# A change to a kernel

A Trainium2 kernel in Tile. Each change is traced through the code before it is run; then its result is given, and at the end why.

## The inputs

The reference program's inputs, by name, type and shape:

~~~text
x: float32 [1875, 256]
src: int32 [31875]
dst: int32 [31875]
edge_attr_32: float32 [31875, 32]
edge_type_8: int32 [31875]
edge_weight: float32 [31875]
L0_gnn_W1: float32 [4, 256, 256]
L0_gnn_b1: float32 [4, 256]
L0_gnn_W2: float32 [4, 256, 256]
L0_gnn_b2: float32 [4, 256]
L0_gnn_eW: float32 [4, 32, 256]
L0_gnn_eb: float32 [4, 256]
L0_gnn_eps: float32 [4]
L0_gnn_gamma: float32 [4, 256]
L0_gnn_beta: float32 [4, 256]
L0_ffn_attention_mask: float32 [8, 1, 1, 256]
L0_ffn_wr: float32 [256, 1]
L0_ffn_br: float32 [1]
L0_ffn_w1: float32 [256, 1024]
L0_ffn_b1: float32 [1024]
L0_ffn_w2: float32 [1024, 256]
L0_ffn_b2: float32 [256]
L1_gnn_W: float32 [8, 256, 256]
L1_gnn_attn_src: float32 [8, 32]
L1_gnn_attn_dst: float32 [8, 32]
L1_ffn_gate_w: float32 [256, 8]
L1_ffn_gate_b: float32 [8]
L1_ffn_w1: float32 [8, 256, 1024]
L1_ffn_b1: float32 [8, 1024]
L1_ffn_w2: float32 [8, 1024, 256]
L1_ffn_b2: float32 [8, 256]
L2_gnn_W1: float32 [256, 256]
L2_gnn_b1: float32 [256]
L2_gnn_W2: float32 [256, 256]
L2_gnn_b2: float32 [256]
L2_ffn_Wr: float32 [256, 8]
L2_ffn_br: float32 [8]
L2_ffn_ln_g: float32 [8, 256]
L2_ffn_ln_b: float32 [8, 256]
L2_ffn_W1: float32 [8, 256, 1024]
L2_ffn_b1: float32 [8, 1024]
L2_ffn_W2: float32 [8, 1024, 256]
L2_ffn_b2: float32 [8, 256]
L3_gnn_W: float32 [256, 256]
L3_gnn_b: float32 [256]
L3_ffn_gate_w: float32 [256, 16]
L3_ffn_gate_b: float32 [16]
L3_ffn_w1: float32 [16, 256, 512]
L3_ffn_b1: float32 [16, 512]
L3_ffn_w2: float32 [16, 512, 256]
L3_ffn_b2: float32 [16, 256]
L3_ffn_gamma: float32 [256]
L3_ffn_beta: float32 [256]
~~~

## The kernel

This version passes the check below. Parts that the changes do not touch are left out, as marked.

~~~python
from contextlib import ExitStack
import numpy as np
import concourse.bass as bass
import concourse.tile as tile
from concourse import mybir
from concourse._compat import with_exitstack
F32 = mybir.dt.float32
I32 = mybir.dt.int32
BF16 = mybir.dt.bfloat16
AF = mybir.ActivationFunctionType
ALU = mybir.AluOpType
AX = mybir.AxisListType
PSUM = bass.MemoryType.PSUM
DRAM = bass.MemoryType.DRAM
P = 128
N = 1875
NT = 15
NP = NT * P
# ... lines 19 to 21 left out
D = 256
KD = D // P
ED = 32
# ... lines 25 to 35 left out
WT = 18
WLAST = 12
WIN = [WT] * (NT - 1) + [WLAST]
WCOL = sum(WIN)
WG = 7
GN = 16
GT = 3
NG = NP // GN
GP = P // GN
GCOL = NG * GT
# ... lines 46 to 49 left out
def bcast(ap, n):
    return bass.AP(tensor=ap.tensor, offset=ap.offset, ap=[[0, P], [1, n]])
def by_tile(ap):
    return ap.rearrange("(t p) d -> p t d", p=P)
class Net:
    def __init__(self, ctx, tc, a, out):
        self.tc, self.nc, self.a, self.out = tc, tc.nc, a, out
        self.const = ctx.enter_context(tc.tile_pool(name="const", bufs=1))
        self.dram = ctx.enter_context(tc.tile_pool(name="dram", bufs=1, space=DRAM))
# ... lines 59 to 75 left out
        self.before = const.tile([P, P], F32, name="before")
        nc.vector.tensor_scalar(self.before, jp, 0.0, None, op0=ALU.is_lt)
# ... lines 78 to 112 left out
    def plan(self):
# ... lines 114 to 119 left out
        ) as ps:
# ... lines 121 to 126 left out
            rows = sb.tile([half, 2, 5, P], F32, name="rows")
            for h in range(2):
                for i0, n in ((2, 1), (0, 2), (3, 2)):
# ... lines 130 to 133 left out
                    nc.scalar.copy(rows[:, h, i0:i0 + n, :], t)
                nc.sync.dma_start(
                    self.lin.rearrange("i (h k p) -> h k i p", h=2, p=P)[h], rows[:, h])
# ... lines 137 to 141 left out
            long = sb.tile([P, ET - GT], F32, name="long")
            nc.vector.tensor_tensor(long, grp[:, GT:], grp[:, :ET - GT], ALU.is_equal)
# ... lines 144 to 149 left out
            nc.vector.tensor_tensor(fell, rows[:, :, 2, 0:P - 1], rows[:, :, 2, 1:P], ALU.is_gt)
# ... lines 151 to 160 left out
            nc.vector.tensor_scalar(n[:, NT - 1:NT], st[:, NT - 1:NT], -1.0,
                                    float(E + P * (WT - WLAST)), op0=ALU.mult, op1=ALU.add)
            most = sb.tile([1, 5], F32, name="most")
            nc.vector.tensor_reduce(most[:, 0:1], n, AX.X, ALU.max)
            nc.vector.tensor_scalar(most[:, 0:1], most[:, 0:1], float(P * WT), None, op0=ALU.is_le)
# ... lines 166 to 169 left out
            nc.vector.tensor_scalar(self.starts[:, 0:NT - 1], st[:, 0:NT - 1], float(EP - P * WT),
# ... lines 171 to 173 left out
    def windows(self):
        nc, tc, a = self.nc, self.tc, self.a
        one = self.wpool
# ... lines 177 to 188 left out
        ) as ps:
            first = sb.tile([P, NT, WT], F32, name="firstnode")
            nc.gpsimd.iota(first, pattern=[[P, NT], [0, WT]], base=0, channel_multiplier=0,
# ... lines 192 to 195 left out
            for t in range(NT):
                starts.append(nc.values_load(
                    self.starts[0:1, t:t + 1], engines=[mybir.EngineType.SP], min_val=0,
                    max_val=EP - P * WIN[t],
                    skip_runtime_bounds_check_because="counts of edges, held to the range"))
            for ts in groups:
                n = sum(WIN[t] for t in ts)
                c0 = ts[0] * WT
                w = sb.tile([n, 7, P], F32, name=f"rows{ts[0]}")
                for t in ts:
                    r = (t - ts[0]) * WT
                    nc.sync.dma_start(
                        w[r:r + WIN[t], 0:5, :],
                        self.lin[:, bass.ds(starts[t], P * WIN[t])].rearrange(
# ... lines 210 to 215 left out
                cs = slice(c0, c0 + n)
# ... lines 217 to 226 left out
    def group_rows(self, one, sb, ps):
# ... lines 228 to 232 left out
        for j in range(GP):
            lt = sb.tile([P, WCOL], F32, name="g_lt", bufs=2)
            nc.vector.tensor_scalar(lt, self.wdst, float(j * GN), None, op0=ALU.is_lt)
            n = (NT - 1) * WT
            nc.vector.tensor_reduce(less[:, :NT - 1, j:j + 1],
                                    lt[:, :n].rearrange("p (t j) -> p t j", j=WT), AX.X, ALU.add)
            nc.vector.tensor_reduce(less[:, NT - 1, j:j + 1], lt[:, n:], AX.X, ALU.add)
        pc = ps.tile([P, 2, GN * NT], F32, name="padj").rearrange("p i n -> p (i n)")[:, :NG]
        nc.tensor.matmul(pc, self.ones, less.rearrange("p t g -> p (t g)"), start=True, stop=True)
        at = sb.tile([1, NT, GP], F32, name="g_at")
        nc.vector.tensor_copy(at, self.starts[0:1, 0:NT, None].to_broadcast([1, NT, GP]))
        nc.vector.tensor_tensor(at, at, pc[0:1, :].rearrange("p (t g) -> p t g", g=GP), ALU.add)
        start = one.tile([1, NG], I32, name="g_start")
        nc.vector.tensor_scalar(start, at.rearrange("p t g -> p (t g)"), float(EP - GT * P), None,
                                op0=ALU.min)
        self.grows = []
        step = NG // 3
        n = step * GT
        for q in range(3):
            w = one.tile([n, 3, P], F32, name=f"g_rows{q}")
            for g in range(step):
                v = nc.values_load(start[0:1, q * step + g:q * step + g + 1],
                                   engines=[mybir.EngineType.SP], min_val=0, max_val=EP - GT * P,
                                   skip_runtime_bounds_check_because="counts of edges, held to the range")
                self.later(nc.sync.dma_start(
                    w[g * GT:(g + 1) * GT, :, :],
                    self.lin[0:5:2, bass.ds(v, GT * P)].rearrange("i (u p) -> u i p", p=P)))
            self.grows.append(w)
    def group_columns(self, q, sb, ps):
        nc = self.nc
        n = NG // 3 * GT
        w = self.grows[q]
        first = sb.tile([P, NG // 3, GT], F32, name="g_first")
        self.later(nc.gpsimd.iota(first, pattern=[[GN, NG // 3], [0, GT]], base=q * GN * (NG // 3),
                                  channel_multiplier=0, allow_small_or_imprecise_dtypes=True))
        cs = slice(q * n, (q + 1) * n)
        src = sb.tile([P, n], I32, name="g_src")
        high = sb.tile([P, n], I32, name="g_high")
        highf = sb.tile([P, n], F32, name="g_highf")
        for i in range(3):
            pt = ps.tile([P, 2, GN * NT], F32, name="padj").rearrange("p i n -> p (i n)")[:, :n]
            nc.tensor.transpose(pt, w[:, i, :], self.ident[:n, :n])
            if i == 0:
                nc.vector.tensor_copy(src, pt)
                nc.vector.tensor_scalar(high, src, P.bit_length() - 1, None,
                                        op0=ALU.logical_shift_right)
                nc.vector.tensor_copy(highf, high)
                nc.vector.scalar_tensor_tensor(self.grow[:, cs], highf, -float(P), pt,
                                               op0=ALU.mult, op1=ALU.add)
            elif i == 1:
                nc.vector.tensor_tensor(self.gcol[:, cs], pt, first.rearrange("p g u -> p (g u)"),
                                        ALU.subtract)
                nc.vector.scalar_tensor_tensor(self.gcol[:, cs], self.gcol[:, cs], float(NT),
                                               highf, op0=ALU.mult, op1=ALU.add)
            else:
                nc.vector.tensor_copy(self.gwt[:, cs], pt)
    def adjacency(self, pools):
        nc, pin = self.nc, self.later
        for pair in range(NG // 2):
            t, q = divmod(2 * pair, GP)
            if q == 0:
                self.adj_stage = pools["st"].tile([P, NT, P], F32, name="adj")
            pa = pools["ad"].tile([P, 2, GN * NT], F32, name="padj")
            for i in range(2):
                for u in range(GT):
                    c = (2 * pair + i) * GT + u
                    row = pools["r"].tile([P, P], F32, name="row")
                    pin(nc.vector.tensor_scalar(row, self.iota, self.grow[:, c:c + 1], None,
                                                op0=ALU.is_equal))
                    col = pools["c"].tile([P, GN * NT], F32, name="col")
                    pin(nc.vector.tensor_scalar(col, self.wide, self.gcol[:, c:c + 1],
                                                self.gwt[:, c:c + 1], op0=ALU.is_equal,
                                                op1=ALU.mult))
                    yield "rows"
                    pin(nc.tensor.matmul(pa[:, i, :], row, col, start=u == 0, stop=u == GT - 1))
                    if u < GT - 1 or i == 0:
                        yield "sum"
            pin(nc.scalar.copy(
                self.adj_stage[:, :, q * GN:(q + 2) * GN].rearrange("p a (i n) -> p i n a", i=2),
                pa.rearrange("p i (n a) -> p i n a", a=NT)))
            if q == GP - 2:
                nc.sync.dma_start(self.adj[t], self.adj_stage)
# ... lines 315 to 342 stand in the diff
            self.layer0_ffn()
            self.fast_layer1_gnn()
            self.layer1_ffn()
            self.degrees()
            self.fast_layer2_gnn()
            self.layer2_ffn()
            self.fast_layer3_gnn()
            self.layer3_ffn()
        self.store()
    def slow(self):
        self.first_edges()
        self.prepare_experts()
        self.layer0_gnn()
        self.layer0_ffn()
        self.layer1_gnn()
        self.layer1_ffn()
        self.layer2_gnn()
        self.layer2_ffn()
        self.layer3_gnn()
        self.layer3_ffn()
        self.store()
    def store(self):
        full = N // P
        self.nc.sync.dma_start(by_tile(self.out[:full * P, :]), self.x[:, :full, :])
        self.nc.sync.dma_start(self.out[full * P:, :], self.x[:N - full * P, full, :])
    def member(self, out, c, weighted=False):
        nc = self.nc
        if weighted:
            nc.vector.tensor_scalar(out, self.iota, self.wdst[:, c:c + 1], self.wwt[:, c:c + 1],
                                    op0=ALU.is_equal, op1=ALU.mult)
        else:
            nc.vector.tensor_scalar(out, self.iota, self.wdst[:, c:c + 1], None, op0=ALU.is_equal)
    def norm_rows(self, out, x, sb):
        nc = self.nc
        st = sb.tile([P, 6], F32, name="n_st")
        mv = sb.tile([P, 2], F32, name="n_mv")
        nc.vector.bn_stats(st, x)
        nc.vector.bn_aggr(mv, st)
        ve = sb.tile([P, 1], F32, name="n_ve")
        nc.vector.tensor_scalar(ve, mv[:, 1:2], LN_EPS, None, op0=ALU.add)
        rs = sb.tile([P, 1], F32, name="n_rs")
        self.rsqrt(rs, ve, sb)
        nc.vector.tensor_scalar(out, x, mv[:, 0:1], rs, op0=ALU.subtract, op1=ALU.mult)
    def turned(self, out, x, ps, tag="mm"):
        nc = self.nc
        t = ps.tile([P, KD, P], F32, name=tag)
        for c in range(KD):
            nc.tensor.transpose(t[:, c, :], x[:, c * P:(c + 1) * P], self.ident)
        nc.scalar.copy(out, t)
    def fast_layer0_gnn(self):
        nc, tc, a = self.nc, self.tc, self.a
        with ExitStack() as ctx:
            one = ctx.enter_context(tc.tile_pool(name="q1", bufs=1))
            wp = ctx.enter_context(tc.tile_pool(name="qw", bufs=2))
            y = one.tile([P, NT, D], F32, name="y")
            self.adj = self.dram.tile([NT, P, NT, P], F32, name="adj")
            self.wide = one.tile([P, GN * NT], F32, name="wide")
            nc.gpsimd.iota(self.wide, pattern=[[1, GN * NT]], base=0, channel_multiplier=0,
                           allow_small_or_imprecise_dtypes=True)
            h = one.tile([P, NT, D], F32, name="hres")
            tables = [self.dram.tile([NP, D], F32, name=f"qt{l}") for l in range(4)]
            ebs = []
            for l in range(4):
                ebs.append(self.vector_row(one, a["L0_gnn_eb"][l], f"eb{l}"))
            with tc.tile_pool(name="qn", bufs=1) as sb:
                self.layernorm(y, self.x, sb)
                t0 = sb.tile([P, NT, D], F32, name="tab0")
                nc.vector.tensor_tensor(t0, y, ebs[0][:, None, :].to_broadcast([P, NT, D]),
                                        ALU.add)
                nc.sync.dma_start(by_tile(tables[0]), t0)
            starts = self.windows()
            w = self.gine_weights(0, wp)
            pools = {
                "g": ctx.enter_context(tc.tile_pool(name="qg", bufs=10)),
                "m": ctx.enter_context(tc.tile_pool(name="qm", bufs=4)),
                "s": ctx.enter_context(tc.tile_pool(name="qs", bufs=6)),
                "r": ctx.enter_context(tc.tile_pool(name="qr", bufs=4)),
                "e": ctx.enter_context(tc.tile_pool(name="qe", bufs=2)),
                "pe": ctx.enter_context(tc.tile_pool(name="qp", bufs=1, space=PSUM)),
                "pa": ctx.enter_context(tc.tile_pool(name="qa", bufs=2, space=PSUM)),
                "mm": ctx.enter_context(tc.tile_pool(name="qx", bufs=1, space=PSUM)),
                "ad": ctx.enter_context(tc.tile_pool(name="qd", bufs=1, space=PSUM)),
                "st": ctx.enter_context(tc.tile_pool(name="qt", bufs=1)),
                "c": ctx.enter_context(tc.tile_pool(name="qc", bufs=4)),
            }
            self.window_attrs(one, starts)
            with tc.tile_pool(name="gc", bufs=1) as sb:
                self.group_rows(one, sb, pools["ad"])
            pools["gc"] = ctx.enter_context(tc.tile_pool(name="gk", bufs=1))
            self.fast_gine(y, h, tables, ebs, w, wp, pools)
    def gine_weights(self, l, wp):
        nc, a = self.nc, self.a
        nxt = (l + 1) % 4
        w = {
            "w1": self.weight(wp, a["L0_gnn_W1"][l], "w1"),
            "w2": self.weight(wp, a["L0_gnn_W2"][l], "w2"),
            "b1": self.vector_col(wp, a["L0_gnn_b1"][l], D, "b1"),
            "b2": self.vector_row(wp, a["L0_gnn_b2"][l], "b2"),
            "eps": self.vector_row(wp, a["L0_gnn_eps"][l:l + 1], "eps", 1),
            "gam": self.vector_row(wp, a["L0_gnn_gamma"][nxt], "gam"),
            "bet": self.vector_row(wp, a["L0_gnn_beta"][nxt], "bet"),
        }
        nc.vector.tensor_scalar(w["eps"], w["eps"], 1.0, None, op0=ALU.add)
        ew = wp.tile([P, D], F32, name="ew")
        for i in range(4):
            nc.sync.dma_start(ew[i * ED:(i + 1) * ED, :], a["L0_gnn_eW"][l])
        w["ew"] = ew
# ... lines 450 to 463 stand in the diff
            for v in range(2):
                c = t * WT + 2 * k + v
# ... lines 466 to 478 stand in the diff
            ss[q] = pools["s"].tile([P, 2, P], F32, name="s")
            pin(nc.vector.tensor_tensor(
                ss[q], self.iota[:, None, :].to_broadcast([P, 2, P]),
                self.wdst[:, c:c + 2, None].to_broadcast([P, 2, P]), ALU.is_equal))
        def messages(q):
            l, t, k = items[q]
            g = gs.pop(q)
            m = pools["m"].tile([P, 2, D + 1 if l == 0 else D], F32, name="m")
            pin(nc.vector.tensor_tensor(g, g, pes.pop(q), ALU.add))
            pin(nc.scalar.activation(m[:, :, :D], g, AF.Relu))
            if l == 0:
                c = t * WT + 2 * k
                pin(nc.scalar.copy(m[:, :, D:], self.wwt[:, c:c + 2, None]))
            ms[q] = m
        def sums(q):
            l, t, k = items[q]
            if k == 0:
                accs[t] = pools["pa"].tile([P, D + 1 if l == 0 else D], F32, name="acc")
            m, s = ms.pop(q), ss.pop(q)
            end = k == WIN[t] // 2 - 1
            for v in range(2):
                pin(nc.tensor.matmul(accs[t], s[:, v, :], m[:, v, :], start=k == v == 0,
                                     stop=end and v == 1))
            return end
        adj = self.adjacency(pools)
        state = {"g": 0, "units": 0, "at": "pair"}
        def advance():
            state["at"] = next(adj, None)
            state["units"] += 1
        def gathers(to, layer):
            while state["g"] < min(to, total) and items[state["g"]][0] <= layer:
                gather(state["g"])
                state["g"] += 1
        gathers(GATHERS, 0)
        for q in range(AHEAD):
            edges(q)
        members(0)
        messages(0)
        node = None
        for q, (l, t, k) in enumerate(items):
            slot = l * NT + t
            if k == 0:
                if t == 2 and l < 3:
                    ws[l + 1] = self.gine_weights(l + 1, wp)
                if slot == NT + 3:
                    self.prepare_experts()
                if slot in (5, 10, 15):
                    while state["at"] != "pair":
                        advance()
                    self.group_columns(slot // 5 - 1, pools["gc"], pools["ad"])
            if q + AHEAD < total:
                edges(q + AHEAD)
            end = sums(q)
            if end and t == NT - 1:
                for _ in self.fast_gine_node(l, t, accs.pop(t), y, h, tables, ebs, ws[l], pools):
                    pass
            elif node is not None:
                node = next(node, None) and node
            if end and t < NT - 1:
                node = self.fast_gine_node(l, t, accs.pop(t), y, h, tables, ebs, ws[l], pools)
                next(node)
            gathers(q + 1 + GATHERS, l if not (end and t == NT - 1) else l + 1)
            while state["units"] * (total - 110) < (q - 90) * 2 * NG * GT and state["at"]:
                advance()
            if q + 1 < total:
                members(q + 1)
                messages(q + 1)
        while state["at"]:
            advance()
    def fast_gine_node(self, l, t, acc, y, h, tables, ebs, w, pools):
        nc, pin = self.nc, self.later
        sb, ps = pools["e"], pools["mm"]
        yield True
        if l == 0:
            pin(nc.vector.tensor_scalar(self.deg[:, t:t + 1], acc[:, D:D + 1], 1.0, None,
                                        op0=ALU.add))
        z = sb.tile([P, D], F32, name="z")
        pin(nc.vector.scalar_tensor_tensor(z, y[:, t, :], w["eps"], acc[:, :D], op0=ALU.mult,
                                           op1=ALU.add))
        zT = sb.tile([P, KD, P], F32, name="zT")
        pz = ps.tile([P, KD, P], F32, name="mm")
        for c in range(KD):
            pin(nc.tensor.transpose(pz[:, c, :], z[:, c * P:(c + 1) * P], self.ident))
        pin(nc.scalar.copy(zT, pz))
        if l:
            skip = sb.tile([P, D], F32, name="skip")
            pin(nc.vector.tensor_tensor(skip, h[:, t, :], w["b2"], ALU.add))
        yield True
        p1 = ps.tile([P, KD, P], F32, name="mm")
        uT = sb.tile([P, KD, P], F32, name="uT")
        for m in range(KD):
            for kc in range(KD):
                pin(nc.tensor.matmul(p1[:, m, :], w["w1"][:, kc, m * P:(m + 1) * P], zT[:, kc, :],
                                     start=kc == 0, stop=kc == KD - 1))
            pin(nc.scalar.activation(uT[:, m, :], p1[:, m, :], AF.Relu, bias=w["b1"][:, m:m + 1]))
        yield True
        p2 = ps.tile([P, KD, P], F32, name="mm")
        p2 = p2.rearrange("p c n -> p (c n)")
        for kc in range(KD):
            pin(nc.tensor.matmul(p2, uT[:, kc, :], w["w2"][:, kc, :], start=kc == 0,
                                 stop=kc == KD - 1))
        x = h[:, t, :]
        pin(nc.vector.tensor_tensor(x, skip if l else w["b2"], p2, ALU.add))
        st = sb.tile([P, 6], F32, name="n_st")
        mv = sb.tile([P, 2], F32, name="n_mv")
        pin(nc.vector.bn_stats(st, x))
        pin(nc.vector.bn_aggr(mv, st))
        ve = sb.tile([P, 1], F32, name="n_ve")
        pin(nc.vector.tensor_scalar(ve, mv[:, 1:2], LN_EPS, None, op0=ALU.add))
        sd = sb.tile([P, 1], F32, name="n_sd")
        pin(nc.scalar.activation(sd, ve, AF.Sqrt))
        yield True
        rs = sb.tile([P, 1], F32, name="n_rs")
        self.inverse(rs, ve, sd, sb)
        o = y[:, t, :]
        pin(nc.vector.scalar_tensor_tensor(o, x, mv[:, 0:1], w["gam"], op0=ALU.subtract,
                                           op1=ALU.mult))
        pin(nc.vector.scalar_tensor_tensor(o, o, rs, w["bet"], op0=ALU.mult, op1=ALU.add))
        pin(nc.scalar.activation(o, o, AF.Relu))
        if l == 3:
            pin(nc.vector.tensor_tensor(self.x[:, t, :], self.x[:, t, :], o, ALU.add))
        else:
            row = sb.tile([P, D], F32, name="row")
            pin(nc.vector.tensor_tensor(row, o, ebs[l + 1], ALU.add))
            nc.sync.dma_start(tables[l + 1][t * P:(t + 1) * P, :], row)
    def fast_layer1_gnn(self):
        nc, tc, a = self.nc, self.tc, self.a
        width = D + H
        table = self.dram.tile([R * NP, width], F32, name="rq_h")
        with ExitStack() as ctx:
            keep = ctx.enter_context(tc.tile_pool(name="rq0", bufs=1))
            adst = keep.tile([P, NT, R, H], F32, name="adst")
            with ExitStack() as c2:
                one = c2.enter_context(tc.tile_pool(name="rq1", bufs=1))
                sb = c2.enter_context(tc.tile_pool(name="rq2", bufs=2))
                ps = c2.enter_context(tc.tile_pool(name="rqp", bufs=2, space=PSUM))
                att = one.tile([P, KD, 2 * H], F32, name="att")
                nc.vector.memset(att, 0.0)
                for i, n in enumerate(("L1_gnn_attn_src", "L1_gnn_attn_dst")):
                    for h in range(H):
                        q = (h % 4) * HD
                        nc.sync.dma_start(att[q:q + HD, h // 4, i * H + h:i * H + h + 1],
                                          a[n][h:h + 1, :].rearrange("o d -> d o"))
                xl = one.tile([P, NT, D], F32, name="xl")
                self.layernorm(xl, self.x, one)
                xT = one.tile([P, KD, NP], F32, name="xT")
                self.transposed(xT, xl, ps)
                for r in range(R):
                    w = self.weight(sb, a["L1_gnn_W"][r], "w")
                    wx = sb.tile([P, KD, D + 2 * H], F32, name="wx")
                    nc.sync.dma_start(wx[:, :, :D],
                                      a["L1_gnn_WT"][r].rearrange("(c p) m -> p c m", p=P))
                    for c in range(KD):
                        pa = ps.tile([P, 2 * H], F32, name="pa")
                        for kc in range(KD):
                            nc.tensor.matmul(pa, w[:, kc, c * P:(c + 1) * P], att[:, kc, :],
                                             start=kc == 0, stop=kc == KD - 1)
                        nc.vector.tensor_copy(wx[:, c, D:], pa)
                    hr = sb.tile([P, NT, width], F32, name="hr")
                    for t in range(NT):
                        p = ps.tile([P, D + 2 * H], F32, name="ph")
                        for kc in range(KD):
                            nc.tensor.matmul(p, xT[:, kc, t * P:(t + 1) * P], wx[:, kc, :],
                                             start=kc == 0, stop=kc == KD - 1)
                        nc.scalar.copy(hr[:, t, :], p[:, :width])
                        nc.vector.tensor_copy(adst[:, t, r, :], p[:, width:])
                    nc.sync.dma_start(by_tile(table[r * NP:(r + 1) * NP, :]), hr)
            with ExitStack() as c2:
                one = c2.enter_context(tc.tile_pool(name="rq3", bufs=1))
                hot = one.tile([P, WCOL, R], F32, name="typehot")
                nc.vector.tensor_tensor(
                    hot, self.iota[:, None, :R].to_broadcast([P, WCOL, R]),
                    self.wtype[:, :, None].to_broadcast([P, WCOL, R]), ALU.is_equal)
                ad3 = one.tile([P, 3, NT, R * H], BF16, name="ad3")
                with tc.tile_pool(name="rqr", bufs=1) as sb:
                    rest = sb.tile([P, 2, NT, R * H], F32, name="adrest")
                    self.in_three([ad3[:, i] for i in range(3)],
                                  adst.rearrange("p t r h -> p t (r h)"),
                                  [rest[:, i] for i in range(2)])
                pools = {
                    "g": c2.enter_context(tc.tile_pool(name="rqg", bufs=4)),
                    "k": c2.enter_context(tc.tile_pool(name="rqk", bufs=3)),
                    "s": c2.enter_context(tc.tile_pool(name="rqs", bufs=2)),
                    "o": c2.enter_context(tc.tile_pool(name="rqo", bufs=1)),
                    "b": c2.enter_context(tc.tile_pool(name="rqb", bufs=2)),
                    "pt": c2.enter_context(tc.tile_pool(name="rqt", bufs=2, space=PSUM)),
                    "pz": c2.enter_context(tc.tile_pool(name="rqz", bufs=2, space=PSUM)),
                    "pm": c2.enter_context(tc.tile_pool(name="rqm", bufs=1, space=PSUM)),
                    "pa": c2.enter_context(tc.tile_pool(name="rqa", bufs=2, space=PSUM)),
                }
                stage = {}
                for t in range(NT + 2):
                    if t < NT:
                        stage[t] = self.attention_edges(t, table, ad3, hot, pools)
                    if 0 <= t - 1 < NT:
                        self.attention_scores(stage[t - 1], pools)
                    if 0 <= t - 2 < NT:
                        self.attention_sums(stage.pop(t - 2), pools)
                    if 0 <= t - 1 < NT:
                        self.attention_weights(stage[t - 1], pools)
    def in_three(self, out, x, rest):
        nc = self.nc
# ... lines 681 to 685 left out
    def attention_edges(self, t, table, ad3, hot, pools):
        nc = self.nc
        n = WIN[t]
        c0 = t * WT
        sb = pools["b"]
# ... lines 691 to 696 left out
        row = pools["o"].tile([P, n * P], F32, name="dstrow")
        nc.sync.dma_start(row, self.lin[2:3, bass.ds(self.wstarts[t], n * P)].to_broadcast([P, n * P]))
# ... lines 699 to 728 left out
    def attention_scores(self, a, pools):
        nc = self.nc
        t, g, sc = a["t"], a["g"], a["sc"]
        n = WIN[t]
        c0 = t * WT
        sb, ps = pools["b"], pools["pt"]
# ... lines 735 to 755 left out
    def attention_weights(self, a, pools):
        nc = self.nc
        t, g, sc, s16, sT, fm3 = (a[k] for k in ("t", "g", "sc", "s16", "sT", "fm3"))
        n = WIN[t]
        sb = pools["b"]
# ... lines 761 to 787 left out
    def attention_sums(self, a, pools):
        nc = self.nc
        t, g, s = a["t"], a["g"], a["s"]
        n = WIN[t]
        sb = pools["b"]
# ... lines 793 to 839 left out
    def fast_layer2_gnn(self):
        nc, tc, a = self.nc, self.tc, self.a
        with tc.tile_pool(name="q2a", bufs=1) as ap, tc.tile_pool(name="q2", bufs=1) as one:
            ws = [self.gcn_weights(one, i, a[f"L2_gnn_W{i}"], a[f"L2_gnn_b{i}"]) for i in (1, 2)]
# ... lines 844 to 859 left out
            self.fast_gcn("d0", y, adj, ws[0], relu)
            self.fast_gcn("d1", y, adj, ws[1], softmax)
    def fast_layer3_gnn(self):
        nc, tc, a = self.nc, self.tc, self.a
        with tc.tile_pool(name="q3a", bufs=1) as ap, tc.tile_pool(name="q3", bufs=1) as one:
            ws = self.gcn_weights(one, 3, a["L3_gnn_W"], a["L3_gnn_b"])
# ... lines 866 to 874 left out
            self.fast_gcn("d2", xl, adj, ws, add)
# ... lines 876 to 900 left out
    def gather(self, out, table, at):
        self.nc.gpsimd.indirect_dma_start(
            out=out, out_offset=None, in_=table,
            in_offset=bass.IndirectOffsetOnAxis(ap=at, axis=0))
    def scatter(self, table, at, in_, add):
        kw = {"compute_op": ALU.add} if add else {}
        return self.nc.gpsimd.indirect_dma_start(
            out=table, out_offset=bass.IndirectOffsetOnAxis(ap=at, axis=0),
# ... lines 909 to 912 left out
    def apart(self, g, ins):
        self.tc.declare_no_dep(ins.ins, group=f"apart{g}",
                               reason="each row is written once in the group")
# ... lines 916 to 922 left out
    def behind(self, ins, first):
        self.tc.add_manual_dep(
            ins.ins, first.ins.name,
            mybir.DependencyInfo(mybir.DependencyClass.Sync, mybir.DependencyReason.DATA),
            reason="reads rows that the other wrote")
    def tables(self, name, width):
# ... lines 929 to 969 left out
    def transposed(self, out, x, ps, rows=NP):
        nc = self.nc
        for r0 in range(0, rows, CW):
            n = min(CW, rows - r0)
# ... lines 974 to 983 left out
    def vector_row(self, sb, ap, name, n=D):
# ... lines 985 to 996 left out
    def added_up(self, out, tabs, sb, width, first=None):
        nc = self.nc
        for c, t in enumerate(tabs):
            part = sb.tile([P, NT, width], F32, name="part")
            nc.sync.dma_start(part, by_tile(t[0:NP, :]))
            if c == 0 and first is None:
# ... lines 1003 to 1005 left out
    def gine(self, l, y, out, skip):
# ... lines 1007 to 1010 left out
        tabs = self.tables(f"gs{l}_", width)
        with ExitStack() as ctx:
# ... lines 1013 to 1017 left out
            ew = one.tile([ED + 1, D], F32, name="ew")
            nc.sync.dma_start(ew[0:ED, :], a["L0_gnn_eW"][l])
            nc.sync.dma_start(ew[ED:ED + 1, :], a["L0_gnn_eb"][l:l + 1, :])
            for k in range(ET):
                if k % EG == 0:
                    at = ea.tile([ED + 1, EG * P], F32, name="at")
                    nc.sync.dma_start(at[0:ED, :], a["edge_attr_32"][:, k * P:(k + EG) * P])
                    nc.vector.memset(at[ED:ED + 1, :], 1.0)
# ... lines 1026 to 1029 left out
                nc.tensor.matmul(pe, at[:, j * P:(j + 1) * P], ew, start=True, stop=True)
# ... lines 1031 to 1036 left out
        with ExitStack() as ctx:
# ... lines 1038 to 1043 left out
            b2 = self.vector_row(one, a["L0_gnn_b2"][l], "b2")
# ... lines 1045 to 1064 left out
            for t in range(NT):
# ... lines 1066 to 1069 left out
                nc.vector.tensor_tensor(out[:, t, :], b2 if skip is None else skip[:, t, :], p2,
                                        ALU.add)
            if skip is not None:
                nc.vector.tensor_tensor(out, out, b2[:, None, :].to_broadcast([P, NT, D]), ALU.add)
    def spread(self, k, m, width, tabs, sb, ps, weighted=False):
        nc = self.nc
        t = self.dst_row(k, ps)
        s = sb.tile([P, P], F32, name="same")
# ... lines 1078 to 1082 left out
        po = ps.tile([P, width], F32, name="sums")
# ... lines 1084 to 1107 left out
    def ffn_block(self, pools, xT, w1, w2, b1, fc, act, chunk, done):
        nc = self.nc
        sb, ps, po = pools
        cols = slice(chunk * CW, (chunk + 1) * CW)
# ... lines 1112 to 1152 left out
        at = sb.tile([P, NT], F32, name="fm_at")
# ... lines 1154 to 1171 left out
    def gates(self, out, hots, ws, sb, e):
        nc = self.nc
        shape = [P, NT, e]
        nc.vector.tensor_tensor(out, hots[0], ws[0][:, :, None].to_broadcast(shape), ALU.mult)
        nc.vector.tensor_tensor(hots[1], hots[1], ws[1][:, :, None].to_broadcast(shape), ALU.mult)
        nc.vector.tensor_tensor(out, out, hots[1], ALU.add)
    def layer0_ffn(self):
        nc, tc, a = self.nc, self.tc, self.a
        keep = N // 2 - 1
        with ExitStack() as ctx:
# ... lines 1182 to 1188 left out
            b2 = self.vector_row(one, a["L0_ffn_b2"], "b2")
# ... lines 1190 to 1199 left out
                row = sb.tile([P, NP], F32, name="row")
# ... lines 1201 to 1211 left out
                at = sb.tile([P, N], F32, name="at")
# ... lines 1213 to 1233 left out
            def done(t, p):
                y = pools[0].tile([P, D], F32, name="y")
                nc.vector.tensor_tensor(y, b2, p, ALU.add)
# ... lines 1237 to 1241 left out
    def layer1_ffn(self):
# ... lines 1243 to 1247 left out
        with ExitStack() as ctx:
# ... lines 1249 to 1298 left out
            wp = ctx.enter_context(tc.tile_pool(name="f1w", bufs=2))
            sb = ctx.enter_context(tc.tile_pool(name="f1h", bufs=2))
            ps = ctx.enter_context(tc.tile_pool(name="f1q", bufs=2, space=PSUM))
            for e in range(R):
                w1 = self.weight(wp, a["L1_ffn_w1"][e], "w1")
                w2 = self.weight(wp, a["L1_ffn_w2"][e], "w2")
                b1 = self.vector_col(wp, a["L1_ffn_b1"][e], 4 * D, "b1")
                b2 = self.vector_row(wp, a["L1_ffn_b2"][e], "b2")
# ... lines 1307 to 1322 left out
                for i in range(CH):
# ... lines 1324 to 1329 left out
                    nc.vector.tensor_tensor(ye[:n], p2[:n], b2[:n], ALU.add)
# ... lines 1331 to 1373 left out
    def small_columns(self, name, en, vectors, sb):
        nc, a = self.nc, self.a
        w = sum(n // P for _, n in vectors)
# ... lines 1377 to 1386 left out
    def assign(self, hots, en, sb, ps):
        nc = self.nc
        tiles = most_tiles(en)
        shape = [P, NT, en]
        both = sb.tile(shape, F32, name="both")
        nc.vector.tensor_tensor(both, hots[0], hots[1], ALU.add)
        nc.vector.tensor_tensor(both, both, self.valid[:, :, None].to_broadcast(shape), ALU.mult)
        flat = both.rearrange("p t e -> p (t e)")
        within = ps.tile(shape, F32, name="within")
        nc.tensor.matmul(within.rearrange("p t e -> p (t e)"), self.upto, flat, start=True, stop=True)
        total = ps.tile(shape, F32, name="total")
        nc.tensor.matmul(total.rearrange("p t e -> p (t e)"), self.ones, flat, start=True, stop=True)
        seen = sb.tile([P, NT + 1, en], F32, name="seen")
        nc.vector.memset(seen[:, 0, :], -1.0)
        for t in range(NT):
            nc.vector.tensor_tensor(seen[:, t + 1, :], seen[:, t, :], total[:, t, :], ALU.add)
# ... lines 1403 to 1425 left out
        at = sb.tile(shape, F32, name="at")
# ... lines 1427 to 1442 left out
    def dispatch(self, slots, at, ws, rows):
        nc = self.nc
        g = self.group()
        for i in range(2):
            nc.vector.tensor_copy(rows[:, :, i, D:D + 1], ws[i][:, :, None])
            nc.vector.tensor_scalar(rows[:, :, i, D + 1:], self.token[:, :, None], float(i * NP), None,
                                    op0=ALU.add)
        for t in range(NT):
            for i in range(2):
                self.apart(g, self.scatter(slots, at[i][:, t:t + 1], rows[:, t, i, :], False))
        return self.complete(g)
    def few_experts(self, pre, act, en, f, expert, filled, slots, outs, small, acc, w1n, w2n,
# ... lines 1455 to 1459 left out
        with ExitStack() as ctx:
            wp = ctx.enter_context(tc.tile_pool(name=f"{pre}w", bufs=2))
# ... lines 1462 to 1465 left out
            for k in range(most_tiles(en)):
                e = nc.values_load(expert[0:1, k:k + 1], engines=[mybir.EngineType.SP], min_val=0,
                                   max_val=en - 1,
                                   skip_runtime_bounds_check_because="held to the last expert")
                x = sb.tile([P, SH, D + 2], F32, name="xe")
                self.behind(nc.sync.dma_start(x, by_tile(slots[k * SL:(k + 1) * SL, :])), filled)
                w1 = wp.tile([P, KD, f], F32, name="w1")
                nc.sync.dma_start(w1, a[w1n][bass.ds(e, 1)].rearrange("o (c p) m -> p (o c) m", p=P))
                v = wp.tile([P, w], F32, name="cols")
                nc.sync.dma_start(v, small.rearrange("(e p) w -> e p w", p=P)[bass.ds(e, 1)]
                                  .rearrange("o p w -> p (o w)"))
                w2 = wp.tile([P, fc, D], F32, name="w2")
                nc.sync.dma_start(w2, a[w2n][bass.ds(e, 1)].rearrange("o (c p) m -> p (o c) m", p=P))
# ... lines 1479 to 1516 left out
    def gated_biases(self, acc, gate, en, b2n, sb, ps):
        nc = self.nc
        b2 = sb.tile([en, D], F32, name="b2")
        nc.sync.dma_start(b2, self.a[b2n])
        for t in range(NT):
# ... lines 1522 to 1526 left out
            nc.tensor.matmul(pb, gT, b2, start=True, stop=True)
# ... lines 1528 to 1536 left out
    def layer2_ffn(self):
        nc, tc, a = self.nc, self.tc, self.a
        with ExitStack() as ctx:
            one = ctx.enter_context(tc.tile_pool(name="f2", bufs=1))
            rows = one.tile([P, NT, 2, D + 2], F32, name="rows")
            ex = ExitStack()
            with ex:
# ... lines 1544 to 1563 left out
                self.layernorm(rows[:, :, 0, 0:D], xl, sb)
                nc.scalar.copy(rows[:, :, 1, 0:D], rows[:, :, 0, 0:D])
                filled = self.dispatch(self.room2[0], at, tops, rows)
# ... lines 1567 to 1571 left out
    def layer3_ffn(self):
        nc, tc, a = self.nc, self.tc, self.a
        en = 16
        with ExitStack() as ctx:
            one = ctx.enter_context(tc.tile_pool(name="f3", bufs=1))
            y = one.tile([P, NT, D], F32, name="y")
            rows = one.tile([P, NT, 2, D + 2], F32, name="rows")
            ex = ExitStack()
            with ex:
# ... lines 1581 to 1599 left out
                for i in range(2):
                    nc.scalar.copy(rows[:, :, i, 0:D], y)
                filled = self.dispatch(self.room3[0], at, [w0, ex_], rows)
# ... lines 1603 to 1613 left out
    def layer1_gnn(self):
# ... lines 1615 to 1617 left out
        at = self.dram.tile([R * NP, 2 * H], F32, name="rg_a")
        am = self.dram.tile([NP, H], F32, name="rg_m")
        maxs = self.tables("rg_mx", H)
        sums = self.tables("rg_s", width)
# ... lines 1622 to 1715 left out
        row = ps.tile([P, H, P], F32, name="srow")
# ... lines 1717 to 1740 left out
    def gcn(self, pre, x, w_ap, b_ap, out):
        nc, tc = self.nc, self.tc
        table = self.dram.tile([NP, D], F32, name=f"{pre}t")
        tabs = self.tables(f"{pre}s", D)
# ... lines 1745 to 1808 left out
def _laid_out(inputs):
# ... lines 1810 to 1813 left out
    a.pop("L0_ffn_attention_mask")
    more = EP - E
# ... lines 1816 to 1820 left out
    a["edge_attr_32"] = np.ascontiguousarray(np.pad(a["edge_attr_32"], ((0, more), (0, 0))).T)
# ... lines 1822 to 1838 left out
~~~

## The check

Each version is built for the chip and then run in the instruction-level simulator with its race detector on. The run must end, and the outputs must be finite and agree with the reference within bounds. A version can fail by a data race, a semaphore race, a deadlock, NaN or inf, wrong values, a read of memory that it has not written, or a refusal by the build. The simulator fills memory that was never written with NaN and refuses most reads of bytes that still belong to an earlier tile. Tile gives a tile its slot at its first write; tiles of one tag take their slots in the order in which the code first writes them, while other ready work may be reordered; a deadlock over slots is found when the kernel is built.

## Change 1, to the kernel above

~~~diff
--- before.py
+++ after.py
@@ -315,28 +315,13 @@
             yield "pair"
     def window_attrs(self, one, starts):
         nc = self.nc
-        self.attr = one.tile([P, NT, 4, P], F32, name="w_attr")
-        self.tail = one.tile([P, -(-NT // 4), 2, P], F32, name="w_tail")
+        self.attr = one.tile([P, NT, -(-WT // 4), P], F32, name="w_attr")
         for t in range(NT):
-            n = WIN[t]
-            v = self.a["edge_attr_32"][:, bass.ds(starts[t], P * n)]
+            v = self.a["edge_attr_32"][:, bass.ds(starts[t], P * WIN[t])].rearrange(
+                "d (j p) -> d j p", p=P)
             for i in range(4):
-                rows = self.attr[i * ED:(i + 1) * ED, t]
-                us = 2 if n >= 10 + 2 * i else 1
-                if n >= 16:
-                    nc.sync.dma_start(
-                        rows.rearrange("d (u v) p -> d u (v p)", u=2),
-                        v[:, :16 * P].rearrange("d (u i n) -> d i u n", u=2, i=4)[:, i])
-                else:
-                    for u in range(us):
-                        o = (8 * u + 2 * i) * P
-                        nc.sync.dma_start(rows[:, 2 * u:2 * u + 2].rearrange("d v p -> d (v p)"),
-                                          v[:, o:o + 2 * P])
-            if n > 16:
-                i = t % 4
-                nc.sync.dma_start(
-                    self.tail[i * ED:(i + 1) * ED, t // 4].rearrange("d v p -> d (v p)"),
-                    v[:, 16 * P:18 * P])
+                k = -(-(WIN[t] - i) // 4)
+                nc.sync.dma_start(self.attr[i * ED:(i + 1) * ED, t, 0:k, :], v[:, i:WIN[t]:4, :])
     def fast(self):
         with self.tc.tile_pool(name="win", bufs=1) as self.wpool:
             self.fast_layer0_gnn()
@@ -450,14 +435,14 @@
         return w
     def fast_gine(self, y, h, tables, ebs, w, wp, pools):
         nc, pin = self.nc, self.later
-        AHEAD, GATHERS = 4, 8
+        AHEAD, GATHERS = 3, 8
         items = []
         for l in range(4):
             for t in range(NT):
                 items += [(l, t, k) for k in range(WIN[t] // 2)]
         total = len(items)
         ws = {0: w}
-        gs, pes, ms, ss, accs = {}, {}, {}, {}, {}
+        gs, pes, ms, ss, accs, both = {}, {}, {}, {}, {}, {}
         def gather(q):
             l, t, k = items[q]
             gs[q] = pools["g"].tile([P, 2, D], F32, name="g")
@@ -466,13 +451,14 @@
                 self.gather(gs[q][:, v, :], tables[l], self.wsrc[:, c:c + 1])
         def edges(q):
             l, t, k = items[q]
-            i = k % 4 if k < 8 else t % 4
-            rows = slice(i * ED, (i + 1) * ED)
-            at = self.attr[rows, t, k // 4 * 2:] if k < 8 else self.tail[rows, t // 4]
-            pes[q] = pools["pe"].tile([P, 2, D], F32, name=f"pe{q % 4}")
+            if q % 2 == 0:
+                both["pe"] = pools["pe"].tile([P, 2, 2, D], F32, name=f"pe{q // 2 % 2}")
+            pes[q] = both["pe"][:, :, q % 2, :]
             for v in range(2):
-                pin(nc.tensor.matmul(pes[q][:, v, :], at[:, v, :], ws[l]["ew"][rows, :],
-                                     start=True, stop=True))
+                j = 2 * k + v
+                rows = slice(j % 4 * ED, (j % 4 + 1) * ED)
+                pin(nc.tensor.matmul(pes[q][:, v, :], self.attr[rows, t, j // 4, :],
+                                     ws[l]["ew"][rows, :], start=True, stop=True))
         def members(q):
             l, t, k = items[q]
             c = t * WT + 2 * k
~~~

### Trace

1. The hunks, in order.
 - `window_attrs`: `self.attr` goes from [P, 15, 4, P] to [P, 15, 5, P] and `self.tail` goes away. Block j of a window now lies on rows 32·(j % 4), column j // 4, with four DMAs per tile.
 - `fast_gine`: `AHEAD` goes from 4 to 3, and a dict `both` is added.
 - `edges`: one PSUM tile [P, 2, 2, D] per two items, tags `pe0` and `pe1`, replaces tags `pe0` to `pe3` of [P, 2, D]. Rows are chosen per v rather than per item.

2. Are all bytes of `attr` that are read also written? For `WIN[t]` = 18, `k = -(-(WIN[t] - i) // 4)` gives 5, 5, 4, 4 for i = 0 to 3. The reads use j = 2k + v, from 0 to 17. At j = 16 and 17 they take column 4 on rows 0 and 32, and i = 0 and 1 wrote five columns. For the last tile, 12 blocks give 3 columns on each i, and j = 11 reads column 2 at i = 3. Column 4 at i = 2 and 3 is never written and never read. This closes by the count.

3. Do the DMA shapes agree? The destination is [32, k, 128]. The source `v[:, i:WIN[t]:4, :]` has blocks i, i+4, and so on: for i = 1 these are 1, 5, 9, 13, 17, five blocks; for i = 3 they are 3, 7, 11, 15, four blocks. The last dim is contiguous in 512-byte runs, and the destination steps partitions in dim 0 only. The source range is still `starts[t]` with 128·WIN[t] columns, as before. No operand is out of bounds. Does anything printed still read `self.tail`? Its old reader in `edges` is removed by the diff.

4. SBUF size. Before: 15·4·512 = 30,720 plus 4·2·512 = 4,096, in all 34,816 bytes per partition. After: 15·5·512 = 38,400. The growth is 3,584 bytes in pool `q1`. Other tiles live at that point are in lines left out, so the total cannot be formed; the growth is small.

5. PSUM size. One `pe` tile is 2·2·256·4 = 4,096 bytes, two banks; two tags with `bufs=1` take four banks. `acc` with `bufs=2` takes two ([P, 257] is 1,028 bytes, one bank each), `mm` one, `padj` one (1,920 bytes). The sum is 8 banks, as before. Within a `pe` tile the strides are v: 512 elements, q % 2: 256 elements, so bank v holds v of both items. Each matmul writes 256 columns inside one bank.

6. The reader. `messages` adds `g` and `pes.pop(q)`, now [P, 2, 256] with a step of one bank. One PSUM input and one SBUF input on VectorE is legal, and the step stays in the same partition, going to the next bank, which the tile owns. The Trainium skill's advanced page says several PSUM banks may be read by one instruction.

7. Slots and deadlock. The prologue issues `edges` 0, 1, 2; iteration q issues `edges(q + 3)`, then `sums(q)`, then `messages(q + 1)`. Pair m (items 2m, 2m + 1) is read last by `messages(2m + 1)`, in iteration 2m. Its tag is taken again for item 2m + 4, in iteration 2m + 1. The reader comes before the new writer in code order, so the wait can be met. First trip: tag `pe0` by items 0 and 1, `pe1` by items 2 and 3 (item 3 in iteration 0), `pe0` again by item 4 in iteration 1, after `messages(1)` in iteration 0. Last: a layer has 14·9 + 6 = 132 items, in all 528, an even number, so item 527 finishes its pair. No deadlock.

8. Does reading one half race with writing the other? Item 2m + 1 is written in iteration 2m − 2, and `messages(2m)` is issued in iteration 2m − 1. Both halves are written first, and PE and VectorE on one bank of one tile are serialised by Tile. `start=True` on item 2m + 1 clears the bank's written-bits but not its data, and no group is left open. Closed for values.

9. Which row tiles write each bank? Each matmul contracts over 32 rows, so its row tile is j % 4.
 - Item 0 (k = 0): v = 0 on rows 0–31 to bank 0; v = 1 on rows 32–63 to bank 1.
 - Item 1 (k = 1): v = 0 is j = 2, rows 64–95 to bank 0; v = 1 is j = 3, rows 96–127 to bank 1.

 So bank 0 takes row tiles 0 and 2, and bank 1 takes row tiles 1 and 3, all on all four output quadrants. Formerly both v of an item used one `rows` slice, and the item had a bank to itself.

10. Are the two writers of bank 0 ordered? The loop `for q in range(AHEAD): edges(q)` issues items 0 and 1 with nothing between on the PE but item 0's v = 1, which sits on another row tile and can itself run alongside. No reader of `pe0` comes between them, so no semaphore round trip does either. The Trainium skill's PSUM page says different row tiles may not access one bank at the same time and that software must synchronise them; it reports a measured collision error or wrong sums. Its tensor engine page gives a start-to-start distance of about 4 ns for matmuls on distinct row groups, against a stream of 256 columns each. Queue order is all that two TensorE writes get from Tile, and that does not separate row tiles. Nothing in `edges` adds a dependency; `pin` is `self.later`, whose body is left out.

11. A middle trip. Items q + 3 and q + 4 are parted by `sums(q)`, two matmuls with 128 contraction rows on all row groups, which perhaps mostly keeps them apart. A pair such as k = 8 of tile 0 and k = 0 of tile 1 (items 8, 9) has the same row tiles, 0 and 1, and is harmless. The exposed place is the prologue.

12. `AHEAD` = 3 changes no other index: `ws[l]` for the next layer is made at t = 2, and the earliest use of it is three items before the layer's end.

13. Weighing. Data layout, slots and PSUM size close. What remains is the bank shared by different row tiles of items 0 and 1, with only queue order between them; this is met at the very first `edges` calls. What is uncertain is whether `self.later` or the builder puts an order there that the printed lines do not show. The forecast is a PSUM bank conflict reported as a race.

Verdict before the run: it fails with a data race (chance of passing: 36 in 100).

### Result

The version failed with a data race.

~~~text
PsumBankConflict: PSUM bank conflict (core 0): PE WRITE(pe0_1150) and the earlier PE WRITE(pe0_1150) both use PSUM bank 0, partitions 0-31, and nothing orders them: the earlier instruction is PE instruction #34 and engine PE is only synchronized with PE instructions through #32. PSUM collision: two Tensor Engine matmuls from different row tiles (stationary operands at SBUF partitions 0 and 64, tiling mode 32x128) write the same PSUM bank quadrant (partitions 0-127 and 0-127) without ordering. The PE array runs different row tiles of one tiling mode concurrently; on trn2 this is NRT error 1004 (PSUM_COLLISION) at 4 or more fp32 columns per matmul and silently wrong sums at 1-2 columns.
Prior Instruction I-1151 :  PE Matmult wait:S[DMAHW1_49]>=112 out=[dt.float32@pe0_1150_set:[[1024, 128], [1, 256]]] in=[dt.float32@ew_462_set:[[256, 32], [1, 256]], dt.float32@w_attr_500_set:[[9600, 32], [1, 128]]] start_tensor_calc=True stop_tensor_calc=True tile_size=(32, 128) tile_position=(0, 0)  update:S[PE_49]++1
Current Instruction I-1153 :  PE Matmult wait:S[DMAHW3_49]>=112 out=[dt.float32@pe0_1150_set+256:[[1024, 128], [1, 256]]] in=[dt.float32@ew_462_set+16384:[[256, 32], [1, 256]], dt.float32@w_attr_500_set+614400:[[9600, 32], [1, 128]]] start_tensor_calc=True stop_tensor_calc=True tile_size=(32, 128) tile_position=(64, 0)  update:S[PE_49]++1
~~~

## Trying a fix

Steps 9 and 10 found it: `pe0_1150`, PSUM bank 0, gets I-1151 from row position 0 and I-1153 from 64, with PE synchronized only through #32. Each bank needs one row tile; choosing the PSUM tile by `k % 2` does so everywhere, keeping `attr` and `AHEAD`.

~~~diff
--- before.py
+++ after.py
@@ -443,5 +443,7 @@
         total = len(items)
         ws = {0: w}
-        gs, pes, ms, ss, accs, both = {}, {}, {}, {}, {}, {}
+        gs, pes, ms, ss, accs = {}, {}, {}, {}, {}
+        both = [pools["pe"].tile([P, 2, 2, D], F32, name=f"pe{i}") for i in range(2)]
+        turn = [0, 0]
         def gather(q):
             l, t, k = items[q]
@@ -452,7 +454,6 @@
         def edges(q):
             l, t, k = items[q]
-            if q % 2 == 0:
-                both["pe"] = pools["pe"].tile([P, 2, 2, D], F32, name=f"pe{q // 2 % 2}")
-            pes[q] = both["pe"][:, :, q % 2, :]
+            pes[q] = both[k % 2][:, :, turn[k % 2], :]
+            turn[k % 2] ^= 1
             for v in range(2):
                 j = 2 * k + v
~~~

Row tile `2 * (k % 2) + v` now owns one of four banks, so queue order suffices. The new risk is overwriting an unread half: before `messages(q + 1)`, items q + 1 to q + 3 are unread, and no three consecutive items share a parity, even across 8, 0 or 5, 0. Two halves therefore suffice. The tiles are allocated once, so no slot is awaited; the four banks remain. A later fault could still be hidden. Chance of passing: 85 in 100.

The patched version passed the check.

The pass confirms that giving each row tile its own bank ends the conflict and that 528 items run correctly with the alternating halves; the patched version was not run on a chip. It cures the fault and keeps the `attr` layout and `AHEAD` = 3. It gives up a fresh tile for each pair of consecutive items. "Each bank needs one row tile" is too strong: an order between the two writes would also do.

## Why change 1 failed

The Trainium skill's PSUM page decides the case: matmuls from different row tiles of one tiling mode must not write one bank quadrant unordered, and disjoint columns do not help. Before the change, one `rows` slice per item and one bank per tag `pe{q % 4}` protected these lines. A chip is harmed as well: that page measures error 1004 at 4 or more fp32 columns per matmul, and each matmul here writes 256.

The trace in hindsight. The forecast was right; steps 9 and 10 decided it.

Step 11 is false in "The exposed place is the prologue". Item 2 is issued in the prologue, but item 3 comes from `edges(q + AHEAD)` in iteration 0, before `sums(0)`. No matmul parts them; their v = 0 blocks are j = 4 and j = 6, again row tiles 0 and 2 in one bank. Step 13 leaves this pair out too, where it says that only the bank of items 0 and 1 remains. The failing run's message names an earlier pair and does not test this one; the patched version puts the two items in different tiles.

Step 11's "mostly keeps them apart" is a guess that no run settles. Step 10 left open what the body of `self.later` does; the result shows that no wait or drain was added there between the two writes of items 0 and 1. The counts of 38,400 bytes, 8 banks and 528 items recount correctly.

To carry over. When a change packs several matmul outputs with a contraction on row tiles smaller than the full 128 rows into one PSUM bank, list the start partition of each stationary operand per bank; two different row tiles that write the same bank quadrant with only queue order between them can collide, even in disjoint columns.
